# A change to a kernel

A Trainium2 kernel in raw Bass. Each change is traced through the code before it is run; then its result is given, and at the end why.

## The inputs

The reference program's inputs, by name, type and shape:

~~~text
x: float32 [4, 256, 256]
itok_BxS_13_99985: int32 [4, 256]
ctx_2048: float32 [4, 256, 256]
L0_attn_Wq1: float32 [256, 128]
L0_attn_Wq2: float32 [128, 512]
L0_attn_Wk1: float32 [256, 128]
L0_attn_Wk2: float32 [128, 512]
L0_attn_Wv: float32 [256, 512]
L0_attn_Wo: float32 [512, 256]
L0_attn_norm_w: float32 [512]
L0_ffn_weight: float32 [256, 256]
L0_ffn_bias: float32 [256]
L1_attn_w_project: float32 [768, 256]
L1_attn_w_out: float32 [256, 256]
L1_xattn_ln_w: float32 [256]
L1_xattn_ln_b: float32 [256]
L1_xattn_wq: float32 [2048, 256]
L1_xattn_wq_scale: float32 []
L1_xattn_q_in_scale: float32 [256]
L1_xattn_wqx: float32 [2048, 256]
L1_xattn_wqx_scale: float32 []
L1_xattn_qx_in_scale: float32 [256]
L1_xattn_wk: float32 [1024, 256]
L1_xattn_wk_scale: float32 []
L1_xattn_k_in_scale: float32 [256]
L1_xattn_wv: float32 [1024, 256]
L1_xattn_wv_scale: float32 []
L1_xattn_v_in_scale: float32 [256]
L1_xattn_w_kv_x: float32 [2048, 256]
L1_xattn_qln_w: float32 [128]
L1_xattn_qln_b: float32 [128]
L1_xattn_kln_w: float32 [128]
L1_xattn_kln_b: float32 [128]
L1_xattn_qxln_w: float32 [128]
L1_xattn_qxln_b: float32 [128]
L1_xattn_kxln_w: float32 [128]
L1_xattn_kxln_b: float32 [128]
L1_xattn_wproj: float32 [256, 4096]
L1_xattn_proj_w_scale: float32 []
L1_xattn_proj_in_scale: float32 []
L1_xattn_proj_smooth: float32 [4096]
L1_ffn_w_router: float32 [256, 128]
L1_ffn_w_gate: float32 [256, 1024]
L1_ffn_w_up: float32 [256, 1024]
L1_ffn_w_down: float32 [128, 256]
L1_ffn_amplitudes: float32 [128, 8, 2]
L1_ffn_expert_scale: float32 [128]
L1_ffn_shared_w_gate: float32 [256, 256]
L1_ffn_shared_w_up: float32 [256, 256]
L1_ffn_shared_w_down: float32 [256, 256]
~~~

## The kernel

This version passes the check below. Parts that the changes do not touch are left out, as marked.

~~~python
from contextlib import ExitStack
import numpy as np
import concourse.bass as bass
from concourse import mybir
F32 = mybir.dt.float32
F32R = mybir.dt.float32r
BF16 = mybir.dt.bfloat16
I32 = mybir.dt.int32
U16 = mybir.dt.uint16
U32 = mybir.dt.uint32
ALU = mybir.AluOpType
ACT = mybir.ActivationFunctionType
AX = mybir.AxisListType
P = 128
B, S, D = 4, 256, 256
# ... lines 16 to 21 left out
NH1, HD1 = 16, 16
G, HPG, HD = 8, 2, 128
# ... lines 24 to 33 left out
class Order:
    def __init__(self, eng, sem, base=0):
        self.eng, self.sem, self.base, self.n = eng, sem, base, 0
    def mark(self, ins):
        ins.then_inc(self.sem, 1)
        self.n += 1
    def wait(self):
        self.eng.wait_ge(self.sem, self.base + self.n)
    def link(self, ins):
        self.mark(ins)
        self.wait()
class Banks:
    def __init__(self, sem, name, first, count):
        self.first, self.count = first, count
        self.full = [sem(f"{name}_full{b}") for b in range(count)]
        self.drained = [sem(f"{name}_drained{b}") for b in range(count)]
    def bank(self, i):
        return self.first + i % self.count
    def claim(self, pe, i, base=0):
        before = base + i // self.count
        if not (isinstance(before, int) and before == 0):
            pe.wait_ge(self.drained[i % self.count], before)
        return self.bank(i)
    def filled(self, ins, i):
        ins.then_inc(self.full[i % self.count], 1)
    def wait_full(self, eng, i, base=0):
        eng.wait_ge(self.full[i % self.count], base + i // self.count + 1)
        return self.bank(i)
    def wait_drained(self, eng, i, base=0):
        eng.wait_ge(self.drained[i % self.count], base + i // self.count + 1)
    def drain(self, ins, i):
        ins.then_inc(self.drained[i % self.count], 1)
# ... lines 66 to 75 left out
        order.link(v.scalar_tensor_tensor(out=y2, in0=y2, scalar=-0.5, in1=val, op0=ALU.mult, op1=ALU.mult))
        order.link(v.scalar_tensor_tensor(out=out, in0=y2, scalar=1.5, in1=out, op0=ALU.add, op1=ALU.mult))
# ... lines 78 to 90 left out
        bank = banks.claim(pe, first + k)
# ... lines 92 to 96 left out
        bank = banks.wait_full(act, first + k)
# ... lines 98 to 102 left out
    def sem(self, name):
        s = self.held.enter_context(self.nc.semaphore(name, num=FIRST_SEM + len(self.own)))
        self.own.append(s.num)
        return s
# ... lines 107 to 113 left out
KINDS = ("q", "qx", "k", "v")
def round_steps(v, order, y, e, out):
    order.link(v.tensor_scalar(e.bitcast(U16), y.bitcast(U16), 0x7F80, None, ALU.bitwise_and))
    order.link(v.tensor_scalar(e, e, 2.0 ** -6, 24.0, ALU.max, ALU.mult))
    order.link(v.tensor_tensor(y, y, e, ALU.add))
    return v.tensor_tensor(out, y, e, ALU.subtract)
class Fills:
    def __init__(self, sem, banks):
# ... lines 122 to 134 stand in the diff
    def filled(self, ins, name):
        ins.then_inc(self.full[self.place[name][0]], 1)
    def wait_full(self, eng, name):
        bank, before = self.place[name]
        eng.wait_ge(self.full[bank], before + 1)
        return bank
    def drain(self, ins, name):
        ins.then_inc(self.drained[self.place[name][0]], 1)
    def wait_drained(self, eng, name):
        bank, before = self.place[name]
        eng.wait_ge(self.drained[bank], before + 1)
NF = E2 // P
NH = 2 * NE
NG, HG = 8, 4
# ... lines 149 to 155 stand in the diff
    def take(*names):
        nonlocal at
        for name in names:
            f.plan(ring[at % len(ring)], name)
            at += 1
# ... lines 161 to 182 left out
    ring, at = list(range(4)), 0
# ... lines 184 to 190 left out
    for n in range(NH + 1):
        if n == 4:
            take(("xT", "T", 0, 0), ("xT", "T", 0, 1), ("Yt", 0, 0), ("Yt", 0, 1))
        if n == 7:
# ... lines 195 to 221 stand in the diff
        plan_front(fills)
        both = range(2)
        x_loaded = [st.sem(f"x_loaded{h}") for h in both]
        w1_loaded, w2_loaded, wo_loaded = st.sem("w1_loaded"), st.sem("w2_loaded"), st.sem("wo_loaded")
        ctx_loaded, tern_loaded = st.sem("ctx_loaded"), st.sem("tern_loaded")
        proj_loaded, out_loaded = st.sem("proj_loaded"), st.sem("out_loaded")
        token_loaded, small_loaded, vec_loaded = st.sem("token_loaded"), st.sem("small_loaded"), st.sem("vec_loaded")
        bias_loaded, token_rows = st.sem("bias_loaded"), st.sem("token_rows")
        dve_order, pool_order = st.sem("dve_order"), st.sem("pool_order")
        ident_ready, ternary_ready, wo_ready = st.sem("ident_ready"), st.sem("ternary_ready"), st.sem("wo_ready")
        parity_ready = st.sem("parity_ready")
        moments, root = st.sem("moments"), st.sem("root")
        normed = [st.sem(f"normed{h}") for h in both]
        gated = [st.sem(f"gated{h}") for h in both]
        out_ready = [st.sem(f"out_ready{h}") for h in both]
# ... lines 237 to 243 stand in the diff
        xn, xT = c.xn, c.xT
        hid = [c.work[:, b:b + 2, :] for b in base]
        forget = [c.work[:, b + 2:b + 4, :] for b in base]
# ... lines 247 to 250 left out
        gate = [c.work[:, b + 12:b + 16, :] for b in base]
        square = [[c.work[:, n, :] for n in (b + 16, b + 17, 40, 41)] for b in base]
        hT = [c.work[:, b + 2:b + 6, :] for b in base]
# ... lines 254 to 264 stand in the diff
        raw = c.work[:, 18:27, :].rearrange("p s (r i) -> p s r i", r=2)
        raw_tern = c.work[:, 36, :].rearrange("p (r i) -> p r i", r=2)
        tern = c.work[:, 37:39, :].rearrange("p s (r i) -> p s r i", r=2)
# ... lines 268 to 278 left out
        def group(i):
            h, g = divmod(i, NG)
            s, rest = divmod(g, 4)
# ... lines 282 to 288 stand in the diff
                def whole(w):
                    return a[w].rearrange("(k p) n -> p k n", p=P)
# ... lines 291 to 312 left out
            def _(pe):
# ... lines 314 to 359 left out
                def recur_gates(h, f):
                    cols = slice(f * P, (f + 1) * P)
# ... lines 362 to 446 left out
                def score(i, pair):
                    h, s, j, e = group(i)
                    if i % NG == 0 and pair == 0:
# ... lines 450 to 479 stand in the diff
                        for y in range(2):
# ... lines 481 to 499 stand in the diff
                pe.wait_ge(ident_ready, 1)
                recur_in(0)
# ... lines 502 to 521 left out
                for what in "xqkv":
                    heads_in(0, what)
                for n in range(7, NH + 1):
                    expert(1, n)
# ... lines 526 to 539 stand in the diff
                        heads_out(0)
                    if i == QUANT_STEP:
                        turn_tokens("Q", 0, twice[0], normed_count("Q2"))
# ... lines 543 to 546 left out
            def _(act):
                def take_tokens(stage, h):
                    for k in range(KD):
                        name = ("xT", stage, h, k)
                        bank = fills.wait_full(act, name)
                        fills.drain(act.activation(xT[h][:, k, :], c.ps[:, bank, :], ACT.Copy), name)
                def take_square(name, dst):
                    bank = fills.wait_full(act, name)
                    fills.drain(act.activation(dst.rearrange("p k n -> p (k n)"), c.ps[:, bank, :], ACT.Copy), name)
# ... lines 556 to 575 left out
                def take_expert(h, n):
# ... lines 577 to 582 left out
                    fills.drain(ins, name)
                def take_queries(h):
                    act.wait_ge(parity_ready, 1)
                    for j in range(2):
                        name = ("q", h, j)
                        bank = fills.wait_full(act, name)
# ... lines 589 to 594 stand in the diff
                        name = ("v", h, y)
                        bank = fills.wait_full(act, name)
                        src = c.ps[:, bank, :].rearrange("p (b n) -> p b n", n=2 * HD1)
                        for e in range(2):
                            dst = v_tok[h][:, e, 2 * y:2 * y + 2, :].rearrange("p a n -> p (a n)").rearrange(
                                "p (b n) -> p b n", n=2 * HD1)
                            cols = slice(e * HD1, (e + 1) * HD1)
# ... lines 602 to 622 stand in the diff
                        bank = fills.wait_full(act, name)
                        w, b = VEC["ln_w"] + k, VEC["ln_b"] + k
                        fills.drain(act.activation(xT[h][:, k, :], c.ps[:, bank, :], ACT.Identity,
                                                   scale=c.vec[:, w:w + 1], bias=c.vec[:, b:b + 1]), name)
                    for k in range(KD):
                        fills.wait_drained(act, ("xT", "Q", h, k))
                def scale_kind(h, n):
                    m = len(KINDS) * h + n
                    if n >= 2:
                        act.wait_ge(split_kind, m - 1)
                    for k in range(KD):
                        col = VEC[KINDS[n]] + k
                        act.activation(y16[h][:, n % 2, k * HALF:(k + 1) * HALF], xT[h][:, k, :], ACT.Copy,
                                       scale=c.vec_inv[:, col:col + 1]).then_inc(scaled_kind, 1)
                for at, src, rows in vecs:
                    act.dma_start(c.vec_rows[at:at + rows, :], src.rearrange("(r p) -> r p", p=P)).then_inc(vec_loaded, 16)
# ... lines 639 to 665 left out
                take_tokens("T", 0)
                for n in range(4, 7):
# ... lines 668 to 693 stand in the diff
            @block.vector
            def _(v):
                order = Order(v, dve_order)
                def take_moments(stage, h, src):
                    for t in range(HT):
                        order.mark(v.bn_stats(c.half_stats[:, h, t, :], src[:, t, :]))
                    order.wait()
# ... lines 701 to 718 left out
                def add(kind, h, scale=None):
                    for t in range(HT):
# ... lines 721 to 723 left out
                        if scale is None:
                            ins = v.tensor_tensor(x[h][:, t, :], x[h][:, t, :], y, ALU.add)
                        else:
                            ins = v.scalar_tensor_tensor(out=x[h][:, t, :], in0=y, scalar=scale[:, t:t + 1], in1=x[h][:, t, :],
# ... lines 728 to 732 left out
                def ternary_weight():
# ... lines 734 to 741 left out
                    order.wait()
                    order.link(v.tensor_tensor(above, above, below, ALU.subtract))
                    order.link(v.tensor_tensor(above, above, w, ALU.subtract))
                    v.tensor_tensor(above, above, w, ALU.add).then_inc(ternary_ready, 1)
# ... lines 746 to 748 left out
                def masks():
                    for j in range(1, NE):
                        order.mark(v.tensor_scalar(c.mask[:, j, :], c.tok_col[:], float(j * (VOCAB // NE)), None, ALU.is_ge))
                    order.mark(v.tensor_scalar(c.mask[:, 0, :], c.tok_col[:], float(VOCAB // NE), None, ALU.is_lt))
                    order.wait()
                    for j in range(1, NE - 1):
# ... lines 755 to 763 stand in the diff
                    fills.drain(v.tensor_copy(c.tok_col[:], c.ps[:, bank, P:P + NT]), "vec")
                    fills.wait_drained(v, "vec")
                    order.wait()
# ... lines 767 to 784 left out
                def recur(h, f):
# ... lines 786 to 789 left out
                    for s in range(2):
                        cols = slice(s * S, (s + 1) * S)
# ... lines 792 to 795 left out
                    fills.drain(v.tensor_tensor(gate[h][:, f, :], gate[h][:, f, :], c.ps[:, bank, :], ALU.mult), ("Q", h, f))
# ... lines 797 to 816 left out
                def choose(h, e):
                    for t in range(HT):
                        name = ("acc", h, e, t // 2)
                        bank = fills.wait_full(v, name)
                        ins = v.scalar_tensor_tensor(out=x[h][:, t, :], in0=c.ps[:, bank, t % 2 * D:t % 2 * D + D],
                                                     scalar=c.mask[:, e, HT * h + t:HT * h + t + 1], in1=x[h][:, t, :],
                                                     op0=ALU.mult, op1=ALU.add)
                        if t % 2:
                            fills.drain(ins, name)
                    for y in range(2):
                        fills.wait_drained(v, ("acc", h, e, y))
# ... lines 828 to 861 stand in the diff
                    v.wait_ge(scaled_kind, KD * m + KD)
                    order.link(v.tensor_scalar(y, y, FP8_MAX, -FP8_MAX, ALU.min, ALU.max))
                    if n >= 2:
                        v.wait_ge(split_kind, m - 1)
                    order.link(v.tensor_scalar(e.bitcast(U16), y.bitcast(U16), 0x7F80, None, ALU.bitwise_and))
                    order.link(v.tensor_scalar(e, e, 2.0 ** -6, 24.0, ALU.max, ALU.mult))
                    v.tensor_tensor(y, y, e, ALU.add).then_inc(rounded, 1)
# ... lines 869 to 909 left out
                normalise("C", 0, x[0], xn[0], normed[0])
                choose(1, 1)
# ... lines 912 to 950 stand in the diff
                for n in range(len(KINDS)):
                    quantise(1, n)
            @block.gpsimd
            def _(pool):
                order = Order(pool, pool_order)
# ... lines 956 to 961 stand in the diff
                def constants():
# ... lines 963 to 968 stand in the diff
                    pool.tensor_copy(c.causal16[:], c.causal[:])
                    order.link(pool.iota(c.iota_i[:], pattern=[[1, EXP]], base=0, channel_multiplier=0))
# ... lines 971 to 976 left out
                def root_of(stage, h):
                    i = roots.index((stage, h))
                    pool.wait_ge(moments, HT * (i + 1))
                    order.link(pool.tensor_scalar(c.spread[:, h, :], c.half_mv[:, h, :, 1], LN_EPS, 1.0, ALU.add, ALU.mult))
                    pool.tensor_tensor(c.half_rstd[:, h, :], c.spread[:, h, :], c.minus_half[:, 0:HT], ALU.pow).then_inc(root, 1)
# ... lines 982 to 985 left out
                def add_bias(h):
                    pool.wait_ge(bias_loaded, 16)
                    pool.wait_ge(normed[h], normed_count("T"))
                    pool.tensor_tensor(x[h], x[h], c.bias[:].unsqueeze(1).broadcast_to([P, HT, D]), ALU.add).then_inc(biased, 1)
# ... lines 990 to 1003 stand in the diff
                    y, e = y16[h][:, n % 2, :], e16[h][:, n % 2, :]
                    pool.tensor_tensor(c.xq[:, n, :, h, :], y.rearrange("p (k n) -> p k n", k=KD),
                                       e.rearrange("p (k n) -> p k n", k=KD), ALU.subtract).then_inc(split_kind, 1)
# ... lines 1007 to 1011 left out
                rms(0)
# ... lines 1013 to 1018 stand in the diff
                root_of("C", 0)
                root_of("T", 1)
# ... lines 1021 to 1036 stand in the diff
                    split(1, n)
WEIGHTS, PROBS_T, HEADS_T, OUT, ADD, SCORES = 0, 2, 6, 9, 11, 12
SLOT_FILLS, RING = 16, 4
# ... lines 1040 to 1046 left out
class SlotRing(Banks):
    def before(self, n, j):
        fills = [(m, i) for m in range(n + 1) for i in range(j % RING, SLOT_FILLS, RING) if present(m, i)]
        return fills.index((n, j))
    def claim(self, pe, j, n):
        before = self.before(n, j)
        if not (isinstance(before, int) and before == 0):
            pe.wait_ge(self.drained[j % RING], before)
        return self.bank(j)
    def wait_full(self, eng, j, n):
        eng.wait_ge(self.full[j % RING], self.before(n, j) + 1)
        return self.bank(j)
    def wait_drained(self, eng, j, n):
        eng.wait_ge(self.drained[j % RING], self.before(n, j) + 1)
# ... lines 1061 to 1070 left out
        self.weights = self.n < ITEMS - B
# ... lines 1072 to 1082 left out
W_COLS = {0: (0, 256), 1: (256, 256), 2: (512, 128), 3: (640, 128)}
CENTRED = (0, 1, 2, 4)
def group_attention_stage(nc, c, a):
    with Stage(nc) as st:
        proj = Banks(st.sem, "proj", 0, 4)
        ring = SlotRing(st.sem, "ring", 4, RING)
        first = Banks(st.sem, "first", 4, RING)
# ... lines 1090 to 1105 left out
        with nc.Block() as block:
# ... lines 1107 to 1129 left out
            def _(pe):
                def weights(banks, j, base, w):
                    bank = banks.claim(pe, j, base)
                    if w < 6:
                        rows = ([0, 1], [2, 3], [4], [5], [6], [7])[w]
# ... lines 1135 to 1153 left out
                def project(t, o):
                    b, par = o.s, group_parity(o.g)
                    bank = proj.claim(pe, 2 * t, o.n)
                    def product(bank, at, kind):
                        col, width = W_COLS[kind]
# ... lines 1159 to 1173 left out
                def turn_probs(o):
                    for side in range(2):
                        pe.wait_ge(probs_ready, 2 * o.n + (side - 3))
                        for kt in range(2):
                            j = PROBS_T + 2 * side + kt
                            bank = ring.claim(pe, j, o.n)
                            for i in range(4):
                                last = pe.transpose(c.ps[:, bank, i * P:(i + 1) * P],
                                                    c.probs[:, side, i // 2, i % 2, kt * P:(kt + 1) * P], c.ident[:])
                            ring.filled(last, j)
# ... lines 1184 to 1193 left out
                def average(o):
                    pe.wait_ge(proj_read, 4 * o.n - 4)
                    for side in range(2):
                        bank = ring.claim(pe, OUT + side, o.n)
                        for kt in range(2):
                            j = PROBS_T + 2 * side + kt
                            if j % RING != (OUT + side) % RING:
                                ring.wait_drained(pe, j, o.n)
                            last = pe.matmul(c.ps[:, bank, :], c.values[:, o.seq_of_average, kt, side, :], c.probsT[:, 2 * side + kt, :],
                                             start=kt == 0, stop=kt == 1)
                        ring.filled(last, OUT + side)
# ... lines 1205 to 1248 left out
            def _(act):
                def weights(banks, j, base, w, g):
                    bank = banks.wait_full(act, j, base)
                    par = group_parity(g)
                    if w < 4:
                        col, width = W_COLS[w]
# ... lines 1255 to 1268 left out
                def take_projection(t, o):
                    for i in range(2):
                        bank = proj.wait_full(act, 2 * t + i, o.n)
                        for h in range(3):
                            act.activation(c.squares[:, t, 3 * i + h, :], c.ps[:, bank, h * HD:(h + 1) * HD], ACT.Square,
                                           accum_out=c.head_sum[:, t, 3 * i + h:3 * i + h + 1])
                        act.activation(c.values[:, o.s, t, i, :], c.ps[:, bank, 3 * HD:4 * HD], ACT.Copy).then_inc(proj_read, 1)
                def take_probs(o):
                    for i in (0, 2):
                        bank = ring.wait_full(act, PROBS_T + i, o.n)
                        ring.drain(act.activation(c.probsT[:, i, :], c.ps[:, bank, :], ACT.Copy), PROBS_T + i)
# ... lines 1280 to 1356 left out
                def take_probs(o):
                    for i in (1, 3):
                        bank = ring.wait_full(v, PROBS_T + i, o.n)
                        ring.drain(v.tensor_copy(c.probsT[:, i, :], c.ps[:, bank, :]), PROBS_T + i)
# ... lines 1361 to 1368 left out
                def quantise(o):
                    for side in range(2):
                        ring.wait_drained(v, OUT + side, o.n - 1)
                    order.link(v.tensor_scalar(c.cat_y, c.cat_y, FP8_MAX, -FP8_MAX, ALU.min, ALU.max))
                    round_steps(v, order, c.cat_y, c.cat_e, c.cat[:].rearrange("p i n -> p (i n)")).then_inc(cat_ready, 1)
                def row_max(o, side):
                    for h in range(HPG):
                        j = SCORES + 2 * side + h
                        bank = ring.wait_full(v, j, o.n)
                        i = 4 * side + 2 * h
                        v.tensor_reduce(c.score_bias[:, i:i + 2], c.ps[:, bank, :].rearrange("p (t n) -> p t n", n=S),
                                        AX.X, ALU.max, negate=True).then_inc(biased, 1)
# ... lines 1381 to 1410 left out
            def _(pool):
                order = Order(pool, pool_order)
                def head_scale(o):
                    pool.wait_ge(proj_read, 4 * o.n + 4)
                    rstd = c.head_rstd[:].rearrange("p t h -> p (t h)")
                    total = c.head_sum[:].rearrange("p t h -> p (t h)")
# ... lines 1417 to 1422 left out
def mixed_experts_stage(nc, c, half):
    X_T, ROUTE, SHARED, COEF_T, COEF, Y, MIXED_T = 0, 2, 3, 11, 12, 25, 27
    BASIS = (7, 13, 17, 21)
    with Stage(nc) as st:
        banks = Banks(st.sem, "bank", 0, 8)
# ... lines 1428 to 1430 left out
        xn, xT = c.xn, c.xT
# ... lines 1432 to 1440 left out
        with nc.Block() as block:
# ... lines 1442 to 1506 left out
            def _(act):
# ... lines 1508 to 1511 left out
                for t in range(HT):
                    act.activation(exps[:, t, :], logits[:, t, :], ACT.Exp, bias=c.neg_best[:, t:t + 1],
                                   accum_out=c.exp_sum[:, t:t + 1])
# ... lines 1515 to 1531 left out
            def _(v):
# ... lines 1533 to 1566 left out
                for t in range(HT):
# ... lines 1568 to 1580 left out
                    for k in range(1, NB):
                        ins = v.scalar_tensor_tensor(out=mixed[:, t, :], in0=flat[:, k, :], scalar=c.coef_nb[:, t, k:k + 1],
# ... lines 1583 to 1590 left out
def build(nc, a, out):
    c, kept = Core(), ExitStack()
    with kept:
        held = kept
        def sb(name, *shape, dt=F32):
            return held.enter_context(nc.sbuf_tensor(name, list(shape), dt))
        c.ps = kept.enter_context(nc.psum_tensor("ps", [P, 8, 512], F32))
        c.ident = sb("ident", P, P)
# ... lines 1599 to 1627 left out
            c.xT = sb("xT" + which, P, KD, HALF)
        with ExitStack() as held:
# ... lines 1630 to 1642 left out
            c.causal = sb("causal", P, P)
# ... lines 1644 to 1652 stand in the diff
            c.w_q2 = sb("w_q2", P, E2)
# ... lines 1654 to 1661 left out
            c.work = sb("work", P, 42, 512)
# ... lines 1663 to 1685 left out
                c.heads = sb("heads", P, 2, 2, 6, HD)
                c.values = sb("values", P, B, 2, 2, HD)
                c.qT = sb("qT", P, 2, HPG, S)
                c.kT = sb("kT", P, 2, S)
                c.probs = sb("probs", P, 2, HPG, 2, S)
# ... lines 1691 to 1701 left out
                c.best = sb("best", P, HT, 8)
# ... lines 1703 to 1742 left out
~~~

## The check

Each version is built for the chip and then run in the instruction-level simulator with its race detector on. The run must end, and the outputs must be finite and agree with the reference within bounds. A version can fail by a data race, a semaphore race, a deadlock, NaN or inf, wrong values, a read of memory that it has not written, or a refusal by the build. The simulator fills memory that was never written with NaN and refuses most reads of bytes that still belong to an earlier tile.

## Change 1, to the kernel above

~~~diff
--- before.py
+++ after.py
@@ -122,13 +122,27 @@
         self.full = [sem(f"full{b}") for b in range(banks)]
         self.drained = [sem(f"drained{b}") for b in range(banks)]
         self.place, self.had = {}, [0] * banks
+        self.beside, self.owed = {}, [None] * banks
     def plan(self, bank, name):
         self.place[name] = (bank, self.had[bank])
+        self.beside[name] = self.owed[bank]
+        self.owed[bank] = None
         self.had[bank] += 1
+        if bank % 2:
+            self.owed[bank - 1] = (bank, self.had[bank])
+    def plan_pair(self, bank, name):
+        self.place[name] = (bank, self.had[bank])
+        self.beside[name] = self.owed[bank]
+        self.owed[bank] = None
+        self.had[bank] += 1
+        self.owed[bank + 1] = (bank, self.had[bank])
     def claim(self, pe, name):
         bank, before = self.place[name]
         if before:
             pe.wait_ge(self.drained[bank], before)
+        if self.beside[name]:
+            other, count = self.beside[name]
+            pe.wait_ge(self.drained[other], count)
         return bank
     def bank(self, name):
         return self.place[name][0]
@@ -149,7 +163,7 @@
 STEPS = 2 * NG
 LN_STAGES = ("R", "H", "T", "C", "Q1", "Q2")
 C_SPLIT = {2: "x", 3: "q", 4: "k", 5: "v"}
-OUT_STEP, QUANT_STEP = 10, 13
+OUT_STEP, QUANT_STEP = 9, 12
 SQUARE = ("q", "k", "v", "out")
 def plan_front(f):
     ring, at = list(range(8)), 0
@@ -195,27 +209,40 @@
             take(("xT", "C", 0, 0), ("xT", "C", 0, 1))
             take(*[("q", 0, j) for j in range(2)], *[("k", 0, j) for j in range(2)], *[("v", 0, j) for j in range(2)])
         expert(1, n)
-    ring, at = list(range(4)), 0
-    take(*[("S", 0, n) for n in range(HG)])
-    for n, name in enumerate((("xT", "T", 1, 0), ("xT", "T", 1, 1), ("Yt", 1, 0), ("Yt", 1, 1))):
-        f.plan(4 + n, name)
-    for i in range(STEPS + 3):
+    at = 0
+    def next_pair():
+        nonlocal at
+        at += 1
+        return (0, 2, 4)[(at - 1) % 3]
+    def inserted(*names):
+        bank = next_pair()
+        for n, name in enumerate(names):
+            f.plan(bank + n, name)
+    for pair in range(2):
+        f.plan_pair(next_pair(), ("S", 0, pair))
+    inserted(("xT", "T", 1, 0), ("xT", "T", 1, 1))
+    inserted(("Yt", 1, 0), ("Yt", 1, 1))
+    f.plan(6, ("T", 0))
+    for i in range(STEPS + 2):
         if i + 1 < STEPS:
-            take(*[("S", i + 1, n) for n in range(HG)])
-        if 0 <= i - 1 < STEPS:
-            for m in range(3):
-                f.plan(4 + m, ("P", i - 1, m))
-        if 0 <= i - 2 < STEPS and i % 2 == 0:
-            f.plan(7, ("O", (i - 2) // 2))
+            for pair in range(2):
+                f.plan_pair(next_pair(), ("S", i + 1, pair))
+        if i < STEPS:
+            for pair in range(2):
+                f.plan_pair(next_pair(), ("ST", i, pair))
+        if 0 <= i - 1 < STEPS and i % 2:
+            f.plan(7, ("O", (i - 1) // 2))
+        if i + 1 < STEPS:
+            f.plan(6, ("T", i + 1))
         for h in range(2):
             if h == 1 and i in C_SPLIT:
                 what = C_SPLIT[i]
-                take(*[("xT", "C", 1, k) if what == "x" else (what, 1, k) for k in range(2)])
+                inserted(*[("xT", "C", 1, k) if what == "x" else (what, 1, k) for k in range(2)])
             if i == OUT_STEP + NG * h:
-                take(("Yc", h, 0), ("Yc", h, 1))
+                inserted(("Yc", h, 0), ("Yc", h, 1))
             if h == 0 and i == QUANT_STEP:
-                take(("xT", "Q", 0, 0), ("xT", "Q", 0, 1))
-    take(("xT", "Q", 1, 0), ("xT", "Q", 1, 1))
+                inserted(("xT", "Q", 0, 0), ("xT", "Q", 0, 1))
+    inserted(("xT", "Q", 1, 0), ("xT", "Q", 1, 1))
 def front_stage(nc, c, a):
     with Stage(nc) as st:
         fills = Fills(st.sem, 8)
@@ -237,7 +264,7 @@
         squared, rms_root = st.sem("squared"), st.sem("rms_root")
         opened, hidden_ready, used = st.sem("opened"), st.sem("hidden_ready"), st.sem("used")
         biased, v_zeroed = st.sem("biased"), st.sem("v_zeroed")
-        lowered, inverted, scaled = st.sem("lowered"), st.sem("inverted"), st.sem("scaled")
+        averaged, cleared = st.sem("averaged"), st.sem("cleared")
         scaled_kind, rounded, split_kind = st.sem("scaled_kind"), st.sem("rounded"), st.sem("split_kind")
         base = (0, 18)
         x = [c.x_all[:, h] for h in both]
@@ -254,11 +281,12 @@
         opening = [c.work[:, b + 6:b + 8, :] for b in base]
         gate2 = [c.work[:, b + 8:b + 10, :] for b in base]
         qT = [c.work[:, b:b + 4, :] for b in base]
-        kT = [c.work[:, b + 4:b + 6, :] for b in base]
+        kT = [c.work[:, b + 12:b + 16, :] for b in base]
         v_tok = [c.work[:, b + 6:b + 10, :].rearrange("p (e a) (b n) -> p e (a b) n", e=2, b=2) for b in base]
         oT = [c.work[:, b + 10:b + 12, :] for b in base]
-        probs = [c.work[:, s:s + 3, :].rearrange("p a n -> p (a n)").rearrange("p (h n) -> p h n", h=HG) for s in (36, 39, 12)]
-        pT = [c.work[:, s:s + 3, :] for s in (30, 33)]
+        pT = [c.work[:, s:s + 3, :].rearrange("p a n -> p (a n)").rearrange("p (h n) -> p h n", h=HG) for s in (36, 39)]
+        lifted = [c.work[:, 16, e * S:(e + 1) * S] for e in range(2)]
+        best = [c.work[:, 17, e * S:(e + 1) * S].rearrange("p (t n) -> p t n", t=2) for e in range(2)]
         y16 = [c.work[:, b:b + 2, :].bitcast(BF16) for b in base]
         e16 = [c.work[:, b + 2:b + 4, :].bitcast(BF16) for b in base]
         twice = [c.work[:, b + 4:b + 6, :].rearrange("p a (b n) -> p (a b) n", b=2) for b in base]
@@ -282,7 +310,8 @@
             return h, s, rest // 2, rest % 2
         def normed_count(stage):
             return HT * (("R", "H", "T", "C", "Q2").index(stage) + 1)
-        T_COLS = (slice(0, P), slice(P, P + S))
+        S_COLS = (slice(0, P), slice(P, P + S))
+        T_COLS = (slice(0, S), slice(S, S + P))
         with nc.Block() as block:
             @block.sync
             def _(sp):
@@ -450,30 +479,42 @@
                         for n in range(2):
                             fills.wait_drained(pe, ("q", h, n))
                             fills.wait_drained(pe, ("k", h, n))
-                    heads = (2 * pair, 2 * pair + 1)
-                    banks = [fills.claim(pe, ("S", i, n)) for n in heads]
+                    name = ("S", i, pair)
+                    first = fills.claim(pe, name)
                     for t in range(2):
-                        for n, bank in zip(heads, banks):
-                            rows = slice(32 * n, 32 * n + 32)
-                            pe.matmul(c.ps[:, bank, T_COLS[t]], qT[h][rows, 2 * j + e, s * S + t * P:s * S + (t + 1) * P],
-                                      kT[h][rows, j, s * S:s * S + (t + 1) * P], start=t == 0, stop=False, skip_group_check=True)
-                    for n, bank in zip(heads, banks):
-                        pe.matmul(c.ps[:, bank, 0:P], c.ident16[:], c.causal16[:], start=False, stop=True, skip_group_check=True)
-                        last = pe.matmul(c.ps[:, bank, 2 * P:3 * P], c.ident16[:], c.causal16[:], start=False, stop=True,
-                                         skip_group_check=True)
-                        fills.filled(last, ("S", i, n))
-                def turn_probs(i):
-                    ring = probs[i % 3]
-                    for m in range(3):
-                        pe.wait_ge(scaled, 4 * i + (2 * m + 2 if m < 2 else 4))
-                        bank = fills.claim(pe, ("P", i, m))
-                        for n in range(4):
-                            if m < 2:
-                                head, cols = 2 * m + n // 2, slice(n % 2 * P, n % 2 * P + P)
-                            else:
-                                head, cols = n, slice(2 * P, 3 * P)
-                            last = pe.transpose(c.ps[:, bank, n * P:(n + 1) * P], ring[:, head, cols], c.ident[:])
-                        fills.filled(last, ("P", i, m))
+                        for n in range(2):
+                            rows = slice(64 * pair + 32 * n, 64 * pair + 32 * n + 32)
+                            pe.matmul(c.ps[:, first + n, S_COLS[t]], qT[h][rows, 2 * j + e, s * S + t * P:s * S + (t + 1) * P],
+                                      kT[h][rows, 2 * j + e, s * S:s * S + (t + 1) * P], start=t == 0, stop=False,
+                                      skip_group_check=True)
+                    for n in range(2):
+                        for at in (0, 2 * P):
+                            last = pe.matmul(c.ps[:, first + n, at:at + P], c.ident16[:], c.causal16[:], start=False, stop=True,
+                                             skip_group_check=True)
+                    fills.filled(last, name)
+                def turn_best(i):
+                    for pair in range(2):
+                        fills.wait_drained(pe, ("S", i, pair))
+                    name = ("T", i)
+                    bank = fills.claim(pe, name)
+                    for t in range(2):
+                        last = pe.transpose(c.ps[:, bank, t * P:(t + 1) * P], best[i % 2][:, t, :], c.ident[:])
+                    fills.filled(last, name)
+                def score_turned(i, pair):
+                    h, s, j, e = group(i)
+                    fills.wait_drained(pe, ("T", i))
+                    name = ("ST", i, pair)
+                    first = fills.claim(pe, name)
+                    for t in range(2):
+                        for n in range(2):
+                            rows = slice(64 * pair + 32 * n, 64 * pair + 32 * n + 32)
+                            pe.matmul(c.ps[:, first + n, T_COLS[t]], kT[h][rows, 2 * j + e, s * S + t * P:s * S + (t + 1) * P],
+                                      lifted[i % 2][rows, t * P:S], start=t == 0, stop=False, skip_group_check=True)
+                    for n in range(2):
+                        for at in (0, S):
+                            last = pe.matmul(c.ps[:, first + n, at:at + P], c.causal16[:], c.ident16[:], start=False, stop=True,
+                                             skip_group_check=True)
+                    fills.filled(last, name)
                 def average(i):
                     h, s, j, e = group(i)
                     if i % NG == 0:
@@ -481,19 +522,20 @@
                             fills.wait_drained(pe, ("v", h, y))
                     name = ("O", i // 2)
                     bank = fills.claim(pe, name) if e == 0 else fills.bank(name)
-                    for m in range(3):
-                        fills.wait_drained(pe, ("P", i, m))
-                    turned_ = pT[i % 2]
-                    for n in range(HG):
-                        cols = slice(j * P + 32 * n, j * P + 32 * n + 32)
-                        pe.matmul(c.ps[32 * n:32 * n + 32, bank, 0:S], v_tok[h][:, e, 2 * s, cols],
-                                  turned_[:, n // 2, n % 2 * S:(n % 2 + 1) * S], start=e == 0, stop=False, skip_group_check=True)
-                    for n in range(HG):
-                        cols = slice(j * P + 32 * n, j * P + 32 * n + 32)
-                        last = pe.matmul(c.ps[32 * n:32 * n + 32, bank, P:S], v_tok[h][:, e, 2 * s + 1, cols],
-                                         turned_[:, 2, n * P:(n + 1) * P], start=False, stop=e == 1, skip_group_check=True)
+                    for pair in range(2):
+                        fills.wait_drained(pe, ("ST", i, pair))
+                    for t in range(2):
+                        for total in range(2):
+                            for n in range(HG):
+                                cols = slice(j * P + 32 * n, j * P + 32 * n + 32)
+                                weights = c.ones32[:, e, :] if total else v_tok[h][:, e, 2 * s + t, cols]
+                                last = pe.matmul(c.ps[32 * n:32 * n + 32, bank, total * S + t * P:(total + 1) * S], weights,
+                                                 pT[i % 2][:, n, T_COLS[t]], start=e == 0 and t == 0 and total == 0,
+                                                 stop=e == 1 and t == 1, skip_group_check=True)
                     if e == 1:
                         fills.filled(last, name)
+                    else:
+                        last.then_inc(averaged, 1)
                 def heads_out(h):
                     fills.wait_drained(pe, ("O", 4 * h + 3))
                     project("Yc", h, oT[h], c.w_outT)
@@ -526,14 +568,18 @@
                 score(0, 0)
                 score(0, 1)
                 ternary(1)
-                for i in range(STEPS + 3):
+                turn_best(0)
+                for i in range(STEPS + 2):
                     if i + 1 < STEPS:
                         score(i + 1, 0)
                         score(i + 1, 1)
+                    if i < STEPS:
+                        score_turned(i, 0)
+                        score_turned(i, 1)
                     if 0 <= i - 1 < STEPS:
-                        turn_probs(i - 1)
-                    if 0 <= i - 2 < STEPS:
-                        average(i - 2)
+                        average(i - 1)
+                    if i + 1 < STEPS:
+                        turn_best(i + 1)
                     if i in C_SPLIT:
                         heads_in(1, C_SPLIT[i])
                     if i == OUT_STEP:
@@ -589,6 +635,14 @@
                         for e in range(2):
                             last = act.activation(qT[h][:, 2 * j + e, :], c.ps[:, bank, :], ACT.Copy, scale=c.parity[:, e:e + 1])
                         fills.drain(last, name)
+                def take_keys(h):
+                    for j in range(2):
+                        name = ("k", h, j)
+                        bank = fills.wait_full(act, name)
+                        for e in range(2):
+                            last = act.activation(kT[h][:, 2 * j + e, :], c.ps[:, bank, :], ACT.Identity,
+                                                  scale=c.own_rows[:, e:e + 1], bias=c.one_row[:, 1 - e:2 - e])
+                        fills.drain(last, name)
                 def take_values(h):
                     act.wait_ge(v_zeroed, h + 1)
                     for y in range(2):
@@ -602,21 +656,15 @@
                             last = act.activation(dst[:, :, cols], src[:, :, cols], ACT.Copy)
                         fills.drain(last, name)
                 def exps(i, pair):
-                    act.wait_ge(lowered, 4 * i + 2 * pair + 2)
-                    if i >= 3 and pair == 0:
-                        fills.wait_full(act, ("P", i - 3, 2))
-                    for n in (2 * pair, 2 * pair + 1):
-                        bank = fills.bank(("S", i, n))
-                        for t in range(2):
-                            at = 4 * pair + 2 * t + n % 2
-                            last = act.activation(probs[i % 3][:, n, T_COLS[t]], c.ps[:, bank, T_COLS[t]], ACT.Exp,
-                                                  bias=c.neg_max[:, i % 3, at:at + 1],
-                                                  accum_out=c.row_sum[:, i % 3, at:at + 1])
-                        fills.drain(last, ("S", i, n))
-                def take_probs(i):
-                    name = ("P", i, 0)
-                    bank = fills.wait_full(act, name)
-                    fills.drain(act.activation(pT[i % 2][:, 0, :], c.ps[:, bank, :], ACT.Copy), name)
+                    first = fills.wait_full(act, ("ST", i, pair))
+                    if i >= 2 and pair == 0:
+                        if i % 2:
+                            fills.wait_full(act, ("O", (i - 2) // 2))
+                        else:
+                            act.wait_ge(averaged, (i - 2) // 2 + 1)
+                    for n in range(2):
+                        last = act.activation(pT[i % 2][:, 2 * pair + n, :], c.ps[:, first + n, 0:S + P], ACT.Exp)
+                    fills.drain(last, ("ST", i, pair))
                 def take_affine(h):
                     for k in range(KD):
                         name = ("xT", "Q", h, k)
@@ -668,26 +716,27 @@
                     take_expert(1, n)
                 take_tokens("C", 0)
                 take_queries(0)
+                take_keys(0)
                 take_values(0)
                 take_expert(1, 7)
                 take_tokens("T", 1)
-                for i in range(STEPS + 3):
+                for i in range(STEPS + 2):
                     if i < STEPS:
                         exps(i, 0)
                         exps(i, 1)
-                    what = C_SPLIT.get(i - 1)
+                    what = C_SPLIT.get(i)
                     if what == "x":
                         take_tokens("C", 1)
                     if what == "q":
                         take_queries(1)
+                    if what == "k":
+                        take_keys(1)
                     if what == "v":
                         take_values(1)
-                    if i == QUANT_STEP + 1:
+                    if i == QUANT_STEP:
                         take_affine(0)
-                    if 0 <= i - QUANT_STEP - 2 < len(KINDS):
-                        scale_kind(0, i - QUANT_STEP - 2)
-                    if 0 <= i - 1 < STEPS:
-                        take_probs(i - 1)
+                    if 0 <= i - QUANT_STEP - 1 < len(KINDS):
+                        scale_kind(0, i - QUANT_STEP - 1)
                 take_affine(1)
                 for n in range(len(KINDS)):
                     scale_kind(1, n)
@@ -755,9 +804,12 @@
                         order.link(v.tensor_tensor(c.mask[:, j, :], c.mask[:, j, :], c.mask[:, j + 1, :], ALU.subtract))
                 def parity():
                     v.wait_ge(ident_ready, 1)
-                    order.link(v.tensor_reduce(c.parity[:], c.ident[:].rearrange("p (i e n) -> p e i n", e=2, n=HD1),
+                    order.link(v.tensor_reduce(c.own_rows[:], c.ident[:].rearrange("p (i e n) -> p e i n", e=2, n=HD1),
                                                AX.XY, ALU.add))
-                    v.tensor_scalar(c.parity[:], c.parity[:], 1.0 / float(np.sqrt(HD1)), None, ALU.mult).then_inc(parity_ready, 1)
+                    order.mark(v.tensor_reduce(c.one_row[:], c.ident[:].rearrange("p (i e n) -> p e i n", e=2, n=HD1)[:, :, :, 0],
+                                               AX.X, ALU.add))
+                    order.wait()
+                    v.tensor_scalar(c.parity[:], c.own_rows[:], 1.0 / float(np.sqrt(HD1)), None, ALU.mult).then_inc(parity_ready, 1)
                 def constants():
                     bank = fills.wait_full(v, "vec")
                     order.mark(v.tensor_copy(c.vec[:], c.ps[:, bank, 0:NVEC]))
@@ -828,34 +880,34 @@
                 def ternary_tail(h):
                     v.wait_ge(biased, h + 1)
                     add("Yt", h)
-                def take_keys(h):
-                    for j in range(2):
-                        name = ("k", h, j)
-                        bank = fills.wait_full(v, name)
-                        fills.drain(v.tensor_copy(kT[h][:, j, :], c.ps[:, bank, :]), name)
                 def row_max(i, pair):
-                    first = fills.wait_full(v, ("S", i, 2 * pair))
-                    fills.wait_full(v, ("S", i, 2 * pair + 1))
+                    h, s, j, e = group(i)
+                    name = ("S", i, pair)
+                    first = fills.wait_full(v, name)
+                    if pair == 0:
+                        if i < 2:
+                            v.wait_ge(cleared, 1)
+                        else:
+                            fills.wait_full(v, ("T", i - 2))
+                    at = 64 * pair + HD1 * (1 - e)
                     for t in range(2):
-                        at = 4 * pair + 2 * t
-                        v.tensor_reduce(c.neg_max[:, i % 3, at:at + 2], c.ps[:, first:first + 2, T_COLS[t]], AX.X, ALU.max,
-                                        negate=True).then_inc(lowered, 1)
-                def invert(i, pair):
-                    fills.wait_drained(v, ("S", i, 2 * pair + 1))
-                    if i >= 3:
-                        v.wait_ge(scaled, 4 * (i - 3) + 4)
-                    v.reciprocal(c.row_inv[:, i % 3, 4 * pair:4 * pair + 4],
-                                 c.row_sum[:, i % 3, 4 * pair:4 * pair + 4]).then_inc(inverted, 1)
-                def take_probs(i):
-                    for m in (1, 2):
-                        name = ("P", i, m)
-                        bank = fills.wait_full(v, name)
-                        fills.drain(v.tensor_copy(pT[i % 2][:, m, :], c.ps[:, bank, :]), name)
+                        last = v.tensor_reduce(best[i % 2][:, t, at:at + 33:32], c.ps[:, first:first + 2, S_COLS[t]], AX.X, ALU.max,
+                                               negate=True)
+                    fills.drain(last, name)
+                def lift(i):
+                    h, s, j, e = group(i)
+                    name = ("T", i)
+                    bank = fills.wait_full(v, name)
+                    if i >= 2:
+                        fills.wait_full(v, ("ST", i - 2, 1))
+                    fills.drain(v.tensor_tensor(lifted[i % 2], qT[h][:, 2 * j + e, s * S:(s + 1) * S], c.ps[:, bank, 0:S], ALU.add),
+                                name)
                 def take_heads(i):
                     h, s, j, e = group(i)
                     name = ("O", i // 2)
                     bank = fills.wait_full(v, name)
-                    fills.drain(v.tensor_copy(oT[h][:, j, s * S:(s + 1) * S], c.ps[:, bank, 0:S]), name)
+                    order.link(v.reciprocal(c.row_inv[:], c.ps[:, bank, S:2 * S]))
+                    fills.drain(v.tensor_tensor(oT[h][:, j, s * S:(s + 1) * S], c.ps[:, bank, 0:S], c.row_inv[:], ALU.mult), name)
                 def quantise(h, n):
                     m = len(KINDS) * h + n
                     y, e = y16[h][:, n % 2, :], e16[h][:, n % 2, :]
@@ -912,39 +964,31 @@
                 expert(1, 5)
                 expert(1, 6)
                 choose(1, 2)
-                take_keys(0)
                 expert(1, 7)
                 choose(1, 3)
                 layernorm_x("T", 1)
                 row_max(0, 0)
                 row_max(0, 1)
                 ternary_tail(1)
+                lift(0)
                 layernorm_x("C", 1)
-                for i in range(STEPS + 3):
-                    if i < STEPS:
-                        invert(i, 0)
+                for i in range(STEPS + 2):
                     if i + 1 < STEPS:
                         row_max(i + 1, 0)
-                    if i < STEPS:
-                        invert(i, 1)
-                    if C_SPLIT.get(i - 1) == "k":
-                        take_keys(1)
-                    if i == OUT_STEP + 1:
+                        row_max(i + 1, 1)
+                        lift(i + 1)
+                    if 0 <= i - 1 < STEPS and i % 2 == 0:
+                        take_heads(i - 1)
+                    if i == OUT_STEP:
                         add("Yc", 0)
-                    if i + 1 < STEPS:
-                        row_max(i + 1, 1)
-                    if 0 <= i - 1 < STEPS:
-                        take_probs(i - 1)
-                    if 0 <= i - 2 < STEPS and i % 2:
-                        take_heads(i - 2)
-                    if i == 6:
+                    if i == 7:
                         mixing()
                     if i == OUT_STEP + 1:
                         layernorm("Q1", 0, x[0], xn[0], None)
                     if i == OUT_STEP + 2:
                         layernorm("Q2", 0, xn[0], twice[0], normed[0])
-                    if 0 <= i - QUANT_STEP - 2 < len(KINDS):
-                        quantise(0, i - QUANT_STEP - 2)
+                    if 0 <= i - QUANT_STEP - 1 < len(KINDS):
+                        quantise(0, i - QUANT_STEP - 1)
                 add("Yc", 1)
                 layernorm("Q1", 1, x[1], xn[1], None)
                 layernorm("Q2", 1, xn[1], twice[1], normed[1])
@@ -956,6 +1000,7 @@
                 def prepare():
                     order.link(pool.memset(c.ident[:], 0.0))
                     pool.memset(c.ones[:], 1.0)
+                    order.mark(pool.memset(c.ones32[:], 0.0))
                     order.mark(pool.memset(c.minus_half[:], -0.5))
                     pool.affine_select(out=c.ident[:], in_=c.ident[:], compare_op=ALU.not_equal, fill=1.0, base=0,
                                        pattern=[[-1, P]], channel_multiplier=1).then_inc(ident_ready, 1)
@@ -963,6 +1008,9 @@
                     pool.wait_ge(ident_ready, 1)
                     pool.tensor_scalar(c.centre[:], c.ident[:], -1.0 / HD, 1.0, ALU.add, ALU.mult)
                     pool.tensor_copy(c.ident16[:], c.ident[:])
+                    order.wait()
+                    for e in range(2):
+                        pool.memset(c.ones32[:, e, HD1 * e:HD1 * (e + 1)], 1.0)
                     order.link(pool.memset(c.causal[:], 0.0))
                     order.link(pool.affine_select(out=c.causal[:], in_=c.causal[:], compare_op=ALU.is_ge,
                                                   fill=-1.0e9, base=0, pattern=[[-1, P]], channel_multiplier=1))
@@ -990,14 +1038,8 @@
                 def zero_values(h):
                     pool.wait_ge(hidden_ready, NH * h + NH)
                     pool.memset(v_tok[h].rearrange("p e a n -> p (e a n)"), 0.0).then_inc(v_zeroed, 1)
-                def scale_probs(i, pair):
-                    pool.wait_ge(inverted, 2 * i + pair + 1)
-                    for t in range(2):
-                        at = 4 * pair + 2 * t
-                        p = probs[i % 3][:, 2 * pair:2 * pair + 2, T_COLS[t]]
-                        width = P * (t + 1)
-                        inv = c.row_inv[:, i % 3, at:at + 2].unsqueeze(2).broadcast_to([P, 2, width])
-                        pool.tensor_tensor(p, p, inv, ALU.mult).then_inc(scaled, 1)
+                def clear_best():
+                    pool.memset(c.work[:, 17, :], 0.0).then_inc(cleared, 1)
                 def split(h, n):
                     m = len(KINDS) * h + n
                     pool.wait_ge(rounded, m + 1)
@@ -1013,6 +1055,7 @@
                 root_of("H", 0)
                 rms(1)
                 root_of("H", 1)
+                clear_best()
                 root_of("T", 0)
                 add_bias(0)
                 zero_values(0)
@@ -1021,16 +1064,10 @@
                 add_bias(1)
                 zero_values(1)
                 root_of("C", 1)
-                for i in range(STEPS + 3):
-                    if i < STEPS:
-                        scale_probs(i, 0)
-                        scale_probs(i, 1)
-                    if i == OUT_STEP + 1:
-                        root_of("Q1", 0)
-                    if i == OUT_STEP + 2:
-                        root_of("Q2", 0)
-                    if 0 <= i - QUANT_STEP - 2 < len(KINDS):
-                        split(0, i - QUANT_STEP - 2)
+                root_of("Q1", 0)
+                root_of("Q2", 0)
+                for n in range(len(KINDS)):
+                    split(0, n)
                 root_of("Q1", 1)
                 root_of("Q2", 1)
                 for n in range(len(KINDS)):
@@ -1644,9 +1681,10 @@
             c.causal16 = sb("causal16", P, P, dt=BF16)
             c.ident16 = sb("ident16", P, P, dt=BF16)
             c.parity = sb("parity", P, 2)
-            c.neg_max = sb("neg_max", P, 3, 8)
-            c.row_sum = sb("row_sum", P, 3, 8)
-            c.row_inv = sb("row_inv", P, 3, 8)
+            c.own_rows = sb("own_rows", P, 2)
+            c.one_row = sb("one_row", P, 2)
+            c.ones32 = sb("ones32", P, 2, 32)
+            c.row_inv = sb("row_inv", P, S)
             c.bias = sb("bias", P, D)
             c.w_q1 = sb("w_q1", P, KD, HID)
             c.w_k1 = sb("w_k1", P, KD, HID)
~~~

### Trace

1. The hunks, in order.
- `Fills`: new `beside`/`owed` bookkeeping, `plan_pair`, and an extra wait in `claim`.
- Constants: OUT_STEP 9, QUANT_STEP 12.
- Plan: pairs on banks 0/1, 2/3 and 4/5, "T" on bank 6, "O" on bank 7.
- Semaphores: `lowered`, `inverted` and `scaled` go; `averaged` and `cleared` come.
- Views: `kT` moves to slots b+12..b+15; `pT` at 36..38 and 39..41; `lifted` in slot 16; `best` in slot 17.
- PE: `score` by pairs, `turn_best`, `score_turned`, `average` with row totals, and a new loop order.
- ACT: `take_keys`, `exps` straight into `pT`.
- DVE: `parity`, `row_max`, `lift`, `take_heads` with a reciprocal, and a new loop.
- Pool: `ones32`, `clear_best`, no `scale_probs`, `split(0, n)` in a plain loop.
- `build`: `own_rows`, `one_row`, `ones32`, `row_inv` as [P, S].

2. Pair bookkeeping on banks 0 to 5. `plan_pair(0, A)` raises had[0] to n and sets owed[1] = (0, n). A later `inserted` on the same pair plans bank 0, whose `before` covers A, then bank 1, whose `beside` is (0, n), so bank 1 also waits for A's drain. Planning bank 1 sets owed[0] = (1, m), and the next pair on bank 0 waits for both drained[0] and drained[1]. Two pairs in succession need only drained[0], since one drain covers both banks. Both banks of a pair are protected.

3. Score and row maximum. `first + n` gives 0/1, 2/3 or 4/5, and the matmul rows start at 0, 32, 64 or 96. `row_max` writes `best[i % 2][:, t, at:at+33:32]`, with at = 64 * pair + 16 * (1 - e), the largest column being 80 + 32 = 112, inside 128. Are the other columns ever written? `clear_best` zeroes slot 17, and `if i < 2: v.wait_ge(cleared, 1)` puts that before the first write. For i = 2 `fills.wait_full(v, ("T", i - 2))` holds the rewrite of `best[0]` until the transposes have read it. That closes.

4. New constants. `own_rows` is linked, `one_row` is marked and waited for, and only then does `parity` increment `parity_ready`; ACT waits on that in `take_queries(0)` before `take_keys(0)`. In Pool the zero memset of `ones32` is marked and `order.wait()` comes before the ones. Readers of `ones32` are PE matmuls much later; the remaining handoff passes through lines that are partly left out (`constants` in Pool).

5. `pT` reuse. `exps(2)` waits `averaged >= 1`, raised by `average(0)`; `exps(3)` waits for ("O", 0) full, set by `average(1)`. Each covers the reader of the same `pT` slot. For `lifted`, `lift(2)` waits for ("ST", 0, 1) full, whose matmuls come after those of pair 0 on the in-order PE. The Trainium skill states that MATMULs complete in program order (TensorE page), so both pairs' reads are done. No fault here.

6. Banks 6 and 7. Does the parity rule of `plan` fit them? It has no exception: `if bank % 2: self.owed[bank - 1] = (bank, self.had[bank])`, after had has been raised. Let N be had[7] before the steps.
- ("T", 0) is planned on bank 6 before the loop. It may inherit a front fill of bank 7, finished work.
- Loop i = 0: `i % 2` is 0, no O. `f.plan(6, ("T", 1))` has owed[6] None.
- Loop i = 1: `f.plan(7, ("O", 0))` gives place (7, N), had[7] = N + 1 and owed[6] = (7, N + 1). Next `f.plan(6, ("T", 2))` gives beside[("T", 2)] = (7, N + 1).

So `claim` of ("T", 2) executes `pe.wait_ge(self.drained[7], N + 1)`. Since ("O", 0) sits at count N, its own drain is the increment that brings drained[7] to N + 1.

7. Who can raise drained[7] to N + 1? The drain of ("O", 0) is on DVE in `take_heads(1)`, called at i = 2 under `i % 2 == 0`. It starts with `fills.wait_full(v, ("O", 0))`. That fill is made in `average`, only `if e == 1`. By `group`, e = rest % 2, so i = 0 has e = 0 and i = 1 has e = 1. `average(0)` only does `last.then_inc(averaged, 1)`; `average(1)` fills.

8. PE program by hand.
- i = 0: score(1, 0), score(1, 1), score_turned(0, 0) and (0, 1), no average, `turn_best(1)`, whose claim needs drained[6] for ("T", 0), given by `lift(0)`.
- i = 1: score(2, ...), score_turned(1, ...), `average(0)` which claims bank 7 and leaves it open, then `turn_best(2)`. Its two `wait_drained` on ("S", 2, pair) are met by `row_max(2, ...)` on DVE. Then the claim: drained[6] >= the count after ("T", 1), met by `lift(1)`; then drained[7] >= N + 1.
- i = 2: `average(1)`, the only fill of ("O", 0), is later in the same PE stream.

PE stands at `turn_best(2)` for a drain that needs `average(1)`, behind it. The matmul fill cannot overtake a wait on its own queue.

9. Could another path raise drained[7]? Between the front's last fill of bank 7 and ("O", 0), the plan puts nothing else on 7: the pairs and `inserted` use only 0, 2 and 4 with their neighbours, at most bank 5. Only the N earlier drains exist. Could `beside` have been consumed earlier? owed[6] is set after ("T", 1) was planned, and ("T", 2) is the very next plan on bank 6. The cycle stands.

10. What the other engines do: DVE at i = 1 waits in `lift(2)` for ("T", 2) full, which PE never gives; ACT stops at `exps(2, 0)` for ("ST", 2, 0) full. None can free PE.

11. Remaining places, briefly. `clear_best` shares slot 17 with `square[0]`; it follows `rms(1)` and `root_of("H", 1)` in Pool, while the exact readers of `square[0]` are in left-out lines. `kT` replaces `gate` in b+12..b+15 after the ("k", h, j) fills, which follow the gate's PE reads on that queue. SBUF grows about 1 KiB, small. `row_inv` is linked between the reciprocal and its use, and each DVE instruction in `take_heads` reads one PSUM tensor. Pool `split(0, n)` waits on `rounded`, and the missing interleave costs nothing there.

12. Weighing: possible aliasing in slots 16 and 17 is unproved. The wait of step 6 is fixed by the plan, the same on every schedule, and asks for a drain that depends on later PE work. The forecast is that the run stops in the front stage at the transpose of step 2's maxima, as a deadlock.

Verdict before the run: it deadlocks (chance of passing: 3 in 100).

### Result

The version deadlocked.

~~~text
DeadlockException: Deadlock detected!
simulate(): machine quiescent with 52 timeline(s) still parked — deadlock:
  core 0 I-1971: parked on SemWait { wait: SyncWait { sync_type: semaphore, id: 132, ant_name: Some("full4"), wait_mode: sem_ge_imm, wait_value: Some(14), wait_reg: None }, receive_overhead_ns: 4 }
  core 0 I-2588: parked on SemWait { wait: SyncWait { sync_type: semaphore, id: 134, ant_name: Some("full6"), wait_mode: sem_ge_imm, wait_value: Some(12), wait_reg: None }, receive_overhead_ns: 11 }
  core 0 I-2998: parked on SemWait { wait: SyncWait { sync_type: semaphore, id: 164, ant_name: Some("moments"), wait_mode: sem_ge_imm, wait_value: Some(36), wait_reg: None }, receive_overhead_ns: 35 }
[cut]
~~~

## Trying a fix

Steps 6 to 8 found this fault. The wait for full6 at 12 fits `lift(2)`, and that for full4 at 14 fits `exps(2, 0)`; moments at 36 is likely Pool's `root_of("Q1", 0)`. The repair must confine the cross-bank debt to banks 0 to 5, the only paired ones.

~~~diff
--- before.py
+++ after.py
@@ -129,5 +129,5 @@
         self.owed[bank] = None
         self.had[bank] += 1
-        if bank % 2:
+        if bank in (1, 3, 5):
             self.owed[bank - 1] = (bank, self.had[bank])
     def plan_pair(self, bank, name):
~~~

("T", 2) then waits only for the drain of ("T", 1), which `lift(1)` gives, so PE reaches `average(1)` and fills ("O", 0). Banks 6 and 7 hold single-bank fills, each guarded by its own drained count; pairs keep both waits. Walking the later steps shows no other cycle. The remaining risk is a race hidden so far, chiefly slots 16 and 17 against readers of `square[0]` in left-out lines. A pass is likely. Chance of passing: 83 in 100.

The patched version passed the check.

The pass confirms that the debt from bank 7 to bank 6 was the fault, and the patch cures it; the patched version was not run on a chip. No part of the change is given up. "waits only for the drain of ("T", 1)" holds for the claim alone: `turn_best` first waits for both "S" drains. The parity line still adds waits between single fills on banks 0 to 5, where no pair needs them.

## Why change 1 failed

The rule is that an engine must not wait for a drain that only its own later instruction can bring about. The parity line in `plan` breaks it: it treats banks 6 and 7 as a pair, though no pair ever uses them. Before the change, `claim` waited only for the drain of its own bank, so a fill still open on bank 7 could not hold another bank. The waits are real semaphore waits in the program, so a chip would hang too (not run).

The trace in hindsight. The forecast was right, and steps 6 to 8 decided it. Step 10 placed DVE and ACT where the message shows them. Step 6 left open whether ("T", 0) inherits a debt from a front fill. Steps 4 and 11 left the `ones32` handoff and the `square[0]` readers to left-out lines. The aliasing doubt on slots 16 and 17 is not a second fault found: the patched version keeps those lines and met no error there. That pass settles nothing about the chip.

To carry over. When a bank-planning helper adds waits on the drains of other banks, run it for every bank that it plans, the banks that are never paired too, and check that each added drain does not depend on a fill issued later by the same engine.
